# A change to a kernel

A Trainium2 kernel in raw Bass. Each change is traced through the code before it is run; then its result is given, and at the end why.

## The inputs

From the reference program:

~~~python
kernel_name = 'mk_flamingo_gated_d4_seqx_r8_b01a31'
~~~

The reference program's inputs, by name, type and shape:

~~~text
x: float32 [2, 512, 128]
ctx_768: float32 [2, 154, 96]
mask_1x1xSxS2_bk0: bool [1, 1, 512, 154]
g_xattn: float32 [4]
g_ffn: float32 [4]
L0_xattn_Wq: float32 [128, 1024]
L0_xattn_Wk: float32 [96, 1024]
L0_xattn_Wv: float32 [96, 1024]
L0_xattn_Wo: float32 [1024, 128]
L0_xattn_bo: float32 [128]
L0_ffn_weight: float32 [128, 128]
L0_ffn_bias: float32 [128]
L1_xattn_ln_gamma: float32 [128]
L1_xattn_ln_beta: float32 [128]
L1_xattn_Wq: float32 [128, 1024]
L1_xattn_Wkv: float32 [96, 2048]
L1_xattn_Wo: float32 [1024, 128]
L1_xattn_bo: float32 [128]
L1_ffn_sim_matrix: float32 [128, 16]
L1_ffn_gates: float32 [16]
L1_ffn_q_proj: float32 [16, 128, 64]
L1_ffn_k_proj: float32 [16, 128, 64]
L1_ffn_v_proj: float32 [16, 128, 64]
L1_ffn_o_proj: float32 [16, 64, 128]
L2_xattn_Wq: float32 [128, 128]
L2_xattn_Wk: float32 [128, 96]
L2_xattn_Wv: float32 [128, 96]
L2_xattn_Wo: float32 [128, 128]
L2_xattn_bo: float32 [128]
L2_ffn_shared_up: float32 [2, 64, 128]
L2_ffn_shared_down: float32 [2, 128, 64]
L2_ffn_routed_up: float32 [16, 64, 128]
L2_ffn_routed_down: float32 [16, 128, 64]
L2_ffn_router_w: float32 [16, 128]
L3_xattn_w_q: float32 [128, 128]
L3_xattn_b_q: float32 [128]
L3_xattn_w_k: float32 [96, 128]
L3_xattn_b_k: float32 [128]
L3_xattn_w_v: float32 [96, 128]
L3_xattn_b_v: float32 [128]
L3_xattn_w_o: float32 [128, 128]
L3_xattn_b_o: float32 [128]
L3_ffn_W_r: float32 [128, 128]
L3_ffn_W_k: float32 [128, 128]
L3_ffn_W_v: float32 [128, 128]
L3_ffn_mu_r: float32 [128]
L3_ffn_mu_k: float32 [128]
~~~

## The kernel

This version passes the check below. Parts that the changes do not touch are left out, as marked.

~~~python
import numpy as np
import concourse.bass as bass
from concourse import mybir
from concourse.alu_op_type import AluOpType as ALU
F32 = mybir.dt.float32
BF16 = mybir.dt.bfloat16
F16 = mybir.dt.float16
FP8 = mybir.dt.float8e4
U8 = mybir.dt.uint8
ACT = mybir.ActivationFunctionType
AX = mybir.AxisListType
P = 128
B, SEQ, C = 2, 512, 128
TILES = B * SEQ // P
TPB = SEQ // P
KEYS, KPAD = 154, 160
KREM = KPAD - P
CTX = 96
NE = 16
LN_EPS = 1e-5
LOWEST = -1e30
MASKED_ROW = 1e29
HEADS = [16, 16, 4, 16]
DIM = [64, 64, 32, 8]
UNITS = [h // 4 for h in HEADS]
UNIT0 = [TILES * sum(UNITS[:l]) for l in range(4)]
SCALE = [1.0 / float(np.sqrt(np.float32(d))) for d in DIM]
W128 = {}
W96 = {}
ROWS = {}
def _lay(table, items):
    at = 0
    for name, n in items:
        table[name] = (at, n)
        at += n
    return at
# ... lines 37 to 44 left out
GROUP_AT = [0]
for _g in W128_GROUPS:
    GROUP_AT.append(GROUP_AT[-1] + sum(n for _, n in _g))
GROUP_SHIFT = [0, 0, W128["wqT0"][0] - GROUP_AT[2], W128["wqT0"][0] + GROUP_AT[3] - GROUP_AT[2] - GROUP_AT[3]]
# ... lines 49 to 52 left out
NROWS = _lay(ROWS, [("g", 8), ("bo0", C), ("bo1", C), ("bo2", C), ("bo3", C), ("ffn_bias", C), ("gates", NE)])
def build(nc, x, w128, w96, rows, mask, cf32, cbf, out):
    def sb(name, shape, dt=F32):
        return nc.alloc_sbuf_tensor(name, shape, dt)
    sems = {}
    def sem(name):
        sems[name] = nc.alloc_semaphore(name)
        return sems[name]
    X = sb("X", [P, TILES, C])
    w128_sb = sb("w128_sb", [P, NW128_SB])
    w96_sb = sb("w96_sb", [P, NW96])
# ... lines 64 to 71 left out
    G = [sb(f"G{s}", [P, B, 16, KEYS]) for s in range(2)]
    VOM = [sb(f"VOM{s}", [P, B, 16, C]) for s in range(2)]
    VOR = [sb(f"VOR{s}", [P, B, 4, C]) for s in range(2)]
    KT = sb("KT", [P, 2, B, KPAD])
    VT = sb("VT", [P, 2, B, KPAD])
# ... lines 77 to 80 left out
    xn = sb("xn", [P, 2, C])
    xT = sb("xT", [P, 2, C])
    qT = sb("qT", [P, 2, C])
    E = sb("E", [P, 2, 4, KEYS])
    NM = sb("NM", [P, 2, 4, P])
    NR = sb("NR", [P, 2, 4, KREM])
# ... lines 87 to 90 left out
    PTM = sb("PTM", [P, 2, 4, P])
    PTR = sb("PTR", [P, 2, P])
# ... lines 93 to 98 left out
    YT = sb("YT", [P, B, 1 + SEQ])
# ... lines 100 to 113 left out
    bank = [nc.alloc_psum_tensor(f"bank{i}", [P, 512], F32) for i in range(8)]
    def w(name, n=None, off=0):
        at, size = W128[name]
        at += GROUP_SHIFT[max(i for i in range(4) if at >= GROUP_AT[i])]
        return w128_sb[:, at + off:at + off + (size if n is None else n)]
    def wc(name, n=None, off=0):
        at, size = W96[name]
        return w96_sb[0:CTX, at + off:at + off + (size if n is None else n)]
    at = W96["wk0"][0]
    ys, PC, PCT, ge = (w96_sb[:, at + i * 2 * SEQ:at + (i + 1) * 2 * SEQ].rearrange("p (s n) -> p s n", s=2) for i in range(4))
    def row(name):
        at, size = ROWS[name]
        return rows_sb[:, at:at + size]
    ident = cf_sb[:, 0:P]
    hm3 = cf_sb[:, P:P + 16]
    hm2 = cf_sb[:, P + 16:P + 20]
    identb = cb_sb[:, 0:P]
    causal = cb_sb[:, P:2 * P]
    sel1 = cb_sb[0:96, 2 * P:2 * P + NE * P].rearrange("p (e m) -> p e m", e=NE)
    sel2 = cb_sb[0:96, 2 * P + NE * P:].rearrange("p (e m) -> p e m", e=8)
    in_x, in_rows, in_c, in_mask, in_96 = (sem(n) for n in ("in_x", "in_rows", "in_c", "in_mask", "in_96"))
    in_w = [sem(f"in_w{i}") for i in range(4)]
    out_done = sem("out_done")
    names = ("setup_pool", "mask_ready", "tgh_ready", "tg_ready", "botg_ready", "w8_step", "w8_ready",
             "kv_psum", "kt_sb", "vt_sb", "g_psum", "g_sb", "vo_psum", "vom_sb", "vor_sb", "km_sb",
             "stats", "mvs", "ves", "rstds", "lnout", "xt_psum", "xt_sb", "q_psum", "q_sb",
             "scores", "rawmax", "negmax", "exps", "recips", "probs", "pt_psum", "ptm_sb", "ptr_sb", "pv", "xbias", "xupd",
             "f8", "f8b", "f8t_psum", "f8t_sb", "f0_psum", "f0_16", "f0_b",
             "y_psum", "y_sb", "sq", "sqs", "rns", "lg_psum", "gate", "gate_act", "rw_ready", "rwt_psum", "t3_step", "t3_ready",
             "r_psum", "ys_ready", "qkv_psum", "qkv_sb", "cs", "cmax", "cexp", "cnorm", "ct_psum", "ct_sb", "ca_psum", "cr", "adup_ready",
             "at_psum", "at_sb", "o_psum", "sim_sq", "sim_psum", "sim_ve", "sim_pw", "sim_ready", "sg_e", "sg_1", "sg_ready",
             "up_psum", "gelu_ready", "f3_a", "f3_b", "f3_rk", "f3_th", "f3_relu", "f3_k2", "f3_v", "f3_u")
    S = {n: sem(n) for n in names}
    def ln_index(phase, t, second=False):
        base = {"a0": 0, "f0": 8, "a1": 16, "f1": 32, "a2": 40, "f2": 48, "a3": 56, "f3": 64}[phase]
        return base + (2 * t + second if phase == "a1" else t)
    PHASES = ["a0", "f0", "a1", "f1", "a2", "f2", "a3", "f3"]
    def dve_ln_stats(dve, n, src):
        dve.bn_stats(st6[:, n % 2, :], src).then_inc(S["stats"], 1)
        dve.wait_ge(S["stats"], n + 1)
        dve.bn_aggr(mv[:, n % 2, :], st6[:, n % 2, :]).then_inc(S["mvs"], 1)
    def pool_ln(pool, n):
        pool.wait_ge(S["mvs"], n + 1)
        pool.tensor_scalar(ve[:, n % 2, :], mv[:, n % 2, 1:2], LN_EPS, 1.0, ALU.add, ALU.mult).then_inc(S["ves"], 1)
        pool.wait_ge(S["ves"], n + 1)
        pool.tensor_tensor(rstd[:, n % 2, :], ve[:, n % 2, :], half[:, :], ALU.pow).then_inc(S["rstds"], 1)
    def dve_ln_apply(dve, n, src, dst):
        dve.wait_ge(S["rstds"], n + 1)
        dve.tensor_scalar(dst, src, mv[:, n % 2, 0:1], rstd[:, n % 2, :], ALU.subtract, ALU.mult).then_inc(S["lnout"], 1)
    KV0 = [0, 8, 16, 17, 18]
    def pe_pre16(pe, l):
        g = G[l % 2]
        for blk in range(8):
            n = KV0[l] + blk
            if n >= 1:
                pe.wait_ge(S["kt_sb"], n)
                pe.wait_ge(S["vt_sb"], n)
            pe.matmul(bank[0][:, 0:B * KPAD], wc(f"wk{l}", 128, 128 * blk), wc("ctx"), start=True, stop=True)
            pe.matmul(bank[1][:, 0:B * KPAD], wc(f"wv{l}", 128, 128 * blk), wc("ctx"), start=True, stop=True).then_inc(S["kv_psum"], 1)
            pe.wait_ge(S["kt_sb"], n + 1)
            if n >= 1:
                pe.wait_ge(S["g_sb"], n)
            for j in range(2):
                r = slice(64 * j, 64 * j + 64)
                mm = pe.matmul(bank[2 + j][:, 0:B * KEYS], w(f"wqT{l}", 128, 128 * blk)[r, :], KT[r, n % 2, :, 0:KEYS],
                               start=True, stop=True)
            mm.then_inc(S["g_psum"], 1)
            pe.wait_ge(S["vt_sb"], n + 1)
            if n >= 1:
                pe.wait_ge(S["vom_sb"], n)
            if n >= 2 and blk % 2 == 0:
                pe.wait_ge(S["vor_sb"], n // 2)
            for j in range(2):
                r = slice(64 * j, 64 * j + 64)
                wo = w(f"wo{l}", 128, 128 * blk)[r, :]
                for b in range(B):
                    pe.matmul(bank[4 + 2 * j][:, b * C:(b + 1) * C], VT[r, n % 2, b, 0:P], wo, start=True, stop=True)
                    q = 32 * (2 * (blk % 2) + j)
                    mm = pe.matmul(bank[5 + 2 * j][q:q + 32, b * C:(b + 1) * C], VT[r, n % 2, b, P:KPAD], wo, start=True, stop=True)
            mm.then_inc(S["vo_psum"], 1)
    def act_pre16(act, l):
        for blk in range(8):
            n = KV0[l] + blk
            act.wait_ge(S["kv_psum"], n + 1)
            if n >= 2:
                act.wait_ge(S["g_psum"], n - 1)
            act.activation(KT[:, n % 2, :, :], bank[0][:, 0:B * KPAD].rearrange("p (b k) -> p b k", b=B), ACT.Copy, scale=SCALE[l]).then_inc(S["kt_sb"], 1)
            act.wait_ge(S["g_psum"], n + 1)
            for j in range(2):
                a = act.activation(G[l % 2][:, :, 2 * blk + j, :], bank[2 + j][:, 0:B * KEYS].rearrange("p (b k) -> p b k", b=B), ACT.Copy)
            a.then_inc(S["g_sb"], 1)
    def dve_pre16(dve, l):
        for blk in range(8):
            n = KV0[l] + blk
            dve.wait_ge(S["kv_psum"], n + 1)
            if n >= 2:
                dve.wait_ge(S["vo_psum"], n - 1)
            dve.tensor_copy(VT[:, n % 2, :, :], bank[1][:, 0:B * KPAD].rearrange("p (b k) -> p b k", b=B)).then_inc(S["vt_sb"], 1)
            dve.wait_ge(S["vo_psum"], n + 1)
            for j in range(2):
                last = dve.tensor_copy(VOM[l % 2][:, :, 2 * blk + j, :], bank[4 + 2 * j][:, 0:B * C].rearrange("p (b c) -> p b c", b=B))
            last.then_inc(S["vom_sb"], 1)
            if blk % 2:
                for h in range(4):
                    r = slice(32 * h, 32 * h + 32)
                    last = dve.tensor_copy(VOR[l % 2][r, :, blk // 2, :], bank[5 + 2 * (h % 2)][r, 0:B * C].rearrange("p (b c) -> p b c", b=B))
                last.then_inc(S["vor_sb"], 1)
    def pe_pre1(pe, l):
        n = KV0[l]
        pe.wait_ge(S["kt_sb"], n)
        pe.wait_ge(S["vt_sb"], n)
        if l == 2:
            pe.wait_ge(S["exps"], 2 + UNIT0[2])
            pe.wait_ge(S["ptm_sb"], UNIT0[2])
        pe.matmul(bank[0][:, 0:B * KPAD], wc(f"wk{l}"), wc("ctx"), start=True, stop=True)
        pe.matmul(bank[1][:, 0:B * KPAD], wc(f"wv{l}"), wc("ctx"), start=True, stop=True).then_inc(S["kv_psum"], 1)
        pe.wait_ge(S["vt_sb"], n + 1)
        pe.wait_ge(S["km_sb"], l - 1)
        for b in range(B):
            for g in range(UNITS[l]):
                k = KM0[l] + b * UNITS[l] + g
                pe.wait_ge(S["vom_sb"], 16 + k)
                pe.wait_ge(S["vor_sb"], 8 + k)
                wom = ge_wo(4 * g, 4)
                pe.matmul(bank[2][:, :], VT[:, n % 2, b, 0:P], wom, start=True, stop=True)
                for j in range(4):
                    mm = pe.matmul(bank[3][32 * j:32 * j + 32, 0:C], VT[:, n % 2, b, P:KPAD], ge_wo(4 * g + j, 1), start=True, stop=True)
                mm.then_inc(S["vo_psum"], 1)
    KM0 = [0, 0, 0, 2]
    def ge_wo(h, n):
        buf = (ys, PC, PCT, ge)[h // 4]
        return buf[:, 0, (h % 4) * C:(h % 4 + n) * C]
    def act_pre1(act, l):
        n = KV0[l]
        act.wait_ge(S["kv_psum"], n + 1)
        bias = w("bk3") if l == 3 else 0.0
        act.activation(KT[:, n % 2, :, :], bank[0][:, 0:B * KPAD].rearrange("p (b k) -> p b k", b=B), ACT.Identity,
                       bias=bias).then_inc(S["kt_sb"], 1)
    def dve_pre1(dve, l):
# ... lines 253 to 256 left out
        if l == 3:
            dve.tensor_scalar(VT[:, n % 2, :, :], vsrc, w("bv3"), None, ALU.add).then_inc(S["vt_sb"], 1)
        else:
            dve.tensor_copy(VT[:, n % 2, :, :], vsrc).then_inc(S["vt_sb"], 1)
        for g in range(UNITS[l]):
            last = dve.tensor_tensor(ge_wo(4 * g, 4).rearrange("p (h c) -> p h c", h=4),
                                     w(f"wo{l}").unsqueeze(1).to_broadcast([P, 4, C]),
                                     hm[:, 4 * g:4 * g + 4].unsqueeze(2).to_broadcast([P, 4, C]), ALU.mult)
        last.then_inc(S["km_sb"], 1)
        dve.wait_ge(S["kt_sb"], n + 1)
        for b in range(B):
            last = dve.tensor_tensor(G[l % 2][:, b, 0:HEADS[l], :],
                                     KT[:, n % 2, b, 0:KEYS].unsqueeze(1).to_broadcast([P, HEADS[l], KEYS]),
                                     hm.unsqueeze(2).to_broadcast([P, HEADS[l], KEYS]), ALU.mult)
        last.then_inc(S["g_sb"], 1)
        for b in range(B):
            for g in range(UNITS[l]):
                k = KM0[l] + b * UNITS[l] + g
                dve.wait_ge(S["vo_psum"], 16 + k + 1)
                dve.tensor_copy(VOM[l % 2][:, b, 4 * g:4 * g + 4, :], bank[2][:, :].rearrange("p (h c) -> p h c", h=4)).then_inc(S["vom_sb"], 1)
                dve.tensor_copy(VOR[l % 2][:, b, g, :], bank[3][:, 0:C]).then_inc(S["vor_sb"], 1)
    def sview(u):
        return [bank[2 * (u % 2) + i] for i in range(2)]
    def pe_scores(pe, l, t, g):
        u = UNIT0[l] + UNITS[l] * t + g
        a = TILES * l + t
        pe.wait_ge(S["exps"], u + 1)
        if g == 0:
            pe.wait_ge(S["q_sb"] if l >= 2 else S["xt_sb"], (a + 1) if l < 2 else (a - 2 * TILES + 1))
            if t == 0:
                pe.wait_ge(S["g_sb"], KV0[l + 1])
                if l == 1:
                    pe.wait_ge(S["mask_ready"], 1)
        lhs = (qT if l >= 2 else xT)[:, t % 2, :]
        for i in range(2):
            dst = sview(u)[i][:, 0:2 * KEYS]
            h = 4 * g + 2 * i
            mm = pe.matmul(dst, lhs, G[l % 2][:, t // TPB, h:h + 2, :], start=True, stop=(l != 1))
            if l == 1:
                mm = pe.matmul(dst, identb, maskb[:, t % TPB, :].unsqueeze(1).to_broadcast([P, 2, KEYS]),
                               start=False, stop=True)
        mm.then_inc(S["scores"], 1)
    def dve_max(dve, l, t, g):
        u = UNIT0[l] + UNITS[l] * t + g
        dve.wait_ge(S["scores"], u + 1)
        dve.wait_ge(S["exps"], u + 1)
        for i in range(2):
            last = dve.tensor_reduce((nmr if l == 1 else nm)[:, u % 2, 2 * i:2 * i + 2],
                                     sview(u)[i][:, 0:2 * KEYS].rearrange("p (h k) -> p h k", h=2), AX.X, ALU.max, negate=True)
        if l == 1:
            last.then_inc(S["rawmax"], 1)
            dve.wait_ge(S["rawmax"], u - UNIT0[1] + 1)
            last = dve.tensor_scalar(nm[:, u % 2, :], nmr[:, u % 2, :], MASKED_ROW, None, ALU.min)
        last.then_inc(S["negmax"], 1)
    def act_exp(act, l, t, g):
        u = UNIT0[l] + UNITS[l] * t + g
        act.wait_ge(S["negmax"], u + 1)
        if u >= 2:
            act.wait_ge(S["probs"], u - 1)
        for j in range(4):
            a = act.activation(E[:, u % 2, j, 0:KEYS], sview(u)[j // 2][:, (j % 2) * KEYS:(j % 2 + 1) * KEYS], ACT.Exp,
                               bias=nm[:, u % 2, j:j + 1], accum_out=rs[:, u % 2, j:j + 1])
        a.then_inc(S["exps"], 1)
    def dve_norm(dve, l, t, g):
        u = UNIT0[l] + UNITS[l] * t + g
        dve.wait_ge(S["exps"], u + 3)
        dve.reciprocal(rr[:, u % 2, :], rs[:, u % 2, :]).then_inc(S["recips"], 1)
        dve.wait_ge(S["recips"], u + 1)
        dve.wait_ge(S["pt_psum"], u + 1)
        r = rr[:, u % 2, :].unsqueeze(2)
        dve.tensor_tensor(NM[:, u % 2, :, :], E[:, u % 2, :, 0:P], r.to_broadcast([P, 4, P]), ALU.mult)
        dve.tensor_tensor(NR[:, u % 2, :, 0:KEYS - P], E[:, u % 2, :, P:KEYS], r.to_broadcast([P, 4, KEYS - P]), ALU.mult).then_inc(S["probs"], 1)
    def pe_turn(pe, l, t, g):
        u = UNIT0[l] + UNITS[l] * t + g
        pe.wait_ge(S["probs"], u + 1)
        pe.wait_ge(S["ptm_sb"], u + 2)
        pe.wait_ge(S["ptr_sb"], u + 2)
        for j in range(4):
            pe.transpose(bank[4][:, j * P:(j + 1) * P], NM[:, u % 2, j, :], ident)
        pe.transpose(bank[5][:, 0:P], NR[:, u % 2, :, :], ident).then_inc(S["pt_psum"], 1)
    def act_ptm(act, l, t, g):
        u = UNIT0[l] + UNITS[l] * t + g
        act.wait_ge(S["pt_psum"], u + 3)
        act.wait_ge(S["pv"], u + 1)
        act.activation(PTM[:, u % 2, :, :], bank[4][:, :].rearrange("p (j q) -> p j q", j=4), ACT.Copy).then_inc(S["ptm_sb"], 1)
    def dve_ptr(dve, l, t, g):
        u = UNIT0[l] + UNITS[l] * t + g
        dve.wait_ge(S["pt_psum"], u + 3)
        dve.wait_ge(S["pv"], u + 1)
        dve.tensor_copy(PTR[:, u % 2, :], bank[5][:, 0:P]).then_inc(S["ptr_sb"], 1)
    def pe_pv(pe, l, t, g):
        u = UNIT0[l] + UNITS[l] * t + g
        a = TILES * l + t
        if g == 0:
            pe.wait_ge(S["xupd"], XUPD[l] + t + 2)
            if t == 0:
                pe.wait_ge(S["vom_sb"], [8, 16, 18, 26][l])
                pe.wait_ge(S["vor_sb"], [4, 8, 10, 18][l])
        pe.wait_ge(S["ptm_sb"], u + 3)
        pe.wait_ge(S["ptr_sb"], u + 3)
        o = bank[7][:, 0:C]
        for j in range(4):
            pe.matmul(o, PTM[:, u % 2, j, :], VOM[l % 2][:, t // TPB, 4 * g + j, :], start=(g == 0 and j == 0), stop=False)
        pe.matmul(o, PTR[:, u % 2, :], VOR[l % 2][:, t // TPB, g, :], start=False, stop=(g == UNITS[l] - 1)).then_inc(S["pv"], 1)
    XUPD = [0, 16, 26, 36]
    XDONE = {"a0": 10, "f0": 18, "a1": 26, "f1": 28, "a2": 36, "f2": 38, "a3": 46}
    def pool_xbias(pool, l, t):
        n = ln_index(f"a{l}", t)
        pool.wait_ge(S["lnout"], n + 1)
        if l == 0 and t == 0:
            pool.wait_ge(S["botg_ready"], 4)
        pool.tensor_tensor(X[:, t, :], X[:, t, :], bo_tg[:, l, :], ALU.add).then_inc(S["xbias"], 1)
    def dve_xupd(dve, l, t):
        a = TILES * l + t
        dve.wait_ge(S["pv"], 2 + UNIT0[l] + UNITS[l] * (t + 1))
        dve.wait_ge(S["xbias"], a + 1)
        dve.scalar_tensor_tensor(X[:, t, :], bank[7][:, 0:C], tg[:, l:l + 1], X[:, t, :],
                                 ALU.mult, ALU.add).then_inc(S["xupd"], 1)
    def xready(l, t):
        if l == 0:
            return None
        if l == 1:
            return XDONE["a0"] + t + 1
        return XDONE[f"a{l - 1}"] + t // TPB + 1
    def dve_a_stats(dve, l, t):
        if xready(l, t):
            dve.wait_ge(S["xupd"], xready(l, t))
        elif t == 0:
            dve.wait_ge(in_x, 16)
        dve_ln_stats(dve, ln_index(f"a{l}", t), X[:, t, :])
    def dve_a_apply(dve, l, t):
        n = ln_index(f"a{l}", t)
        a = TILES * l + t
        dve.wait_ge(S["xt_psum"], a + 1)
        dve_ln_apply(dve, n, X[:, t, :], xn[:, t % 2, :])
        if l == 1:
            dve.wait_ge(S["lnout"], n + 1)
            dve_ln_stats(dve, n + 1, xn[:, t % 2, :])
            dve_ln_apply(dve, n + 1, xn[:, t % 2, :], xn[:, t % 2, :])
    def pool_a(pool, l, t):
        n = ln_index(f"a{l}", t)
        pool_ln(pool, n)
        if l == 1:
            pool_ln(pool, n + 1)
        pool_xbias(pool, l, t)
    def pe_xT(pe, l, t):
        n = ln_index(f"a{l}", t, second=(l == 1))
        a = TILES * l + t
        pe.wait_ge(S["lnout"], n + 1)
        if a >= 1:
            pe.wait_ge(S["xt_sb"], a)
        if a > 2 * TILES:
            pe.wait_ge(S["q_sb"], a - 2 * TILES)
        pe.transpose(bank[6][:, 0:P], xn[:, t % 2, :], ident).then_inc(S["xt_psum"], 1)
    def act_xT(act, l, t):
        a = TILES * l + t
        act.wait_ge(S["xt_psum"], a + 3)
        if l < 2:
            if a >= 2:
                act.wait_ge(S["scores"], UNIT0[l] + UNITS[l] * t - UNITS[l] if t >= 1 else UNIT0[l] - UNITS[l - 1])
        elif a - 2 * TILES >= 2:
            act.wait_ge(S["q_psum"], a - 2 * TILES - 1)
        src = bank[6][:, 0:P]
        if l == 1:
            act.activation(xT[:, t % 2, :], src, ACT.Identity, bias=w("beta"), scale=w("gamma")).then_inc(S["xt_sb"], 1)
        else:
            act.activation(xT[:, t % 2, :], src, ACT.Copy).then_inc(S["xt_sb"], 1)
    def pe_q(pe, l, t):
        pe.wait_ge(S["xt_sb"], TILES * l + t + 1)
        pe.matmul(bank[6][:, 0:P], w(f"wq{l}"), xT[:, t % 2, :], start=True, stop=True).then_inc(S["q_psum"], 1)
    def act_q(act, l, t):
        q = TILES * (l - 2) + t
        act.wait_ge(S["q_psum"], q + 1)
        if q >= 2:
            act.wait_ge(S["scores"], UNIT0[l] + UNITS[l] * (t - 1) if t >= 1 else UNIT0[l] - UNITS[l - 1])
        src = bank[6][:, 0:P]
        if l == 3:
            act.activation(qT[:, t % 2, :], src, ACT.Identity, bias=bq_s[:, :], scale=SCALE[l]).then_inc(S["q_sb"], 1)
        else:
            act.activation(qT[:, t % 2, :], src, ACT.Copy, scale=SCALE[l]).then_inc(S["q_sb"], 1)
    bq_s = sb("bq_s", [P, 1])
    def units(l):
        return [(t, g) for t in range(TILES) for g in range(UNITS[l])]
    def attention(l, eng, kind):
        us = units(l)
        n = len(us)
        per = UNITS[l]
        def prep(t, part):
            if t >= TILES:
                return
            if kind == "dve" and part == 0:
                dve_a_stats(eng, l, t)
            if kind == "pool" and part == 0:
                pool_a(eng, l, t)
            if kind == "dve" and part == 1:
                dve_a_apply(eng, l, t)
            if kind == "pe" and part == 2:
                pe_xT(eng, l, t)
            if kind == "act" and part == 2:
                act_xT(eng, l, t)
            if kind == "pe" and part == 3 and l >= 2:
                pe_q(eng, l, t)
            if kind == "act" and part == 3 and l >= 2:
                act_q(eng, l, t)
        for part in range(4):
            prep(0, part)
        for i in range(n + 3):
            if 3 <= i and kind == "dve" and us[i - 3][1] == per - 1:
                dve_xupd(eng, l, us[i - 3][0])
            if 1 <= i <= n and kind == "dve":
                dve_norm(eng, l, *us[i - 1])
            if 2 <= i <= n + 1:
                if kind == "dve":
                    dve_ptr(eng, l, *us[i - 2])
                if kind == "act":
                    act_ptm(eng, l, *us[i - 2])
            if i < n:
                t, g = us[i]
                if kind == "pe":
                    pe_scores(eng, l, t, g)
                if kind == "dve":
                    dve_max(eng, l, t, g)
                if kind == "act":
                    act_exp(eng, l, t, g)
                if per == 1:
                    for part in range(4):
                        prep(t + 1, part)
                else:
                    prep(t + 1, g)
            if 2 <= i <= n + 1 and kind == "pe":
                pe_pv(eng, l, *us[i - 2])
            if 1 <= i <= n and kind == "pe":
                pe_turn(eng, l, *us[i - 1])
    def dve_f0(dve):
        for t in range(TILES):
            n = ln_index("f0", t)
            dve.wait_ge(S["xupd"], 2 + t + 1)
            dve_ln_stats(dve, n, X[:, t, :])
            dve_ln_apply(dve, n, X[:, t, :], xn[:, t % 2, :])
            dve.wait_ge(S["lnout"], n + 1)
            dve.tensor_copy(x8[:, t % 2, :], xn[:, t % 2, :], saturate=False).then_inc(S["f8"], 1)
            dve.wait_ge(S["f8"], t + 1)
            if t >= 2:
                dve.wait_ge(S["f8t_psum"], t - 1)
            dve.tensor_copy(x8b[:, t % 2, :], x8[:, t % 2, :]).then_inc(S["f8b"], 1)
            if t >= 1:
                dve_f0_out(dve, t - 1)
        dve_f0_out(dve, TILES - 1)
    def dve_f0_out(dve, t):
        dve.wait_ge(S["f0_psum"], t + 1)
        dve.tensor_copy(u16[:, t % 2, :], bank[2 + t % 2][:, 0:C]).then_inc(S["f0_16"], 1)
        dve.wait_ge(S["f0_16"], t + 1)
        dve.tensor_tensor(ub[:, t % 2, :], u16[:, t % 2, :], row("ffn_bias"), ALU.add).then_inc(S["f0_b"], 1)
        dve.wait_ge(S["f0_b"], t + 1)
        dve.scalar_tensor_tensor(X[:, t, :], ub[:, t % 2, :], tg[:, 4:5], X[:, t, :], ALU.mult, ALU.add).then_inc(S["xupd"], 1)
    f0T = [bank[i][:, 0:64].bitcast(BF16) for i in range(2)]
    def pe_f0(pe):
        pe.wait_ge(S["w8_ready"], 1)
        pe.wait_ge(S["exps"], 2 + UNIT0[1])
        for t in range(TILES):
            pe.wait_ge(S["f8b"], t + 1)
            if t >= 2:
                pe.wait_ge(S["f8t_sb"], t - 1)
            pe.transpose(f0T[t % 2], x8b[:, t % 2, :], identb).then_inc(S["f8t_psum"], 1)
            pe.wait_ge(S["f8t_sb"], t + 1)
            if t >= 2:
                pe.wait_ge(S["f0_16"], t - 1)
            pe.matmul(bank[2 + t % 2][:, 0:C], x8T[:, t % 2, :], w8T[:, :], start=True, stop=True).then_inc(S["f0_psum"], 1)
    def act_f0(act):
        for t in range(TILES):
            act.wait_ge(S["f8t_psum"], t + 1)
            if t >= 2:
                act.wait_ge(S["f0_psum"], t - 1)
            act.activation(x8T[:, t % 2, :], f0T[t % 2], ACT.Copy).then_inc(S["f8t_sb"], 1)
    FB = {"f1": 0, "f2": 1, "f3": 2}
    def dve_y(dve, f, b):
        for i in range(TPB):
# ... lines 534 to 536 left out
            if i == 0:
                dve.wait_ge(S["xupd"], XDONE[{"f1": "a1", "f2": "a2", "f3": "a3"}[f]] - TILES + TPB * (b + 1))
            dve_ln_stats(dve, n, X[:, t, :])
            if k >= 2:
# ... lines 541 to 544 left out
    def pe_y(pe, f, b):
        for i in range(TPB):
            t = TPB * b + i
            k = TILES * FB[f] + t
            pe.wait_ge(S["lnout"], ln_index(f, t) + 1)
            if k >= 2:
                pe.wait_ge(S["y_sb"], k - 1)
            pe.transpose(bank[6 + t % 2][:, 0:P], xn[:, t % 2, :], ident).then_inc(S["y_psum"], 1)
    def act_y(act, f, b):
        for i in range(TPB):
            t = TPB * b + i
            k = TILES * FB[f] + t
            if f == "f1":
                act.wait_ge(S["lnout"], ln_index(f, t) + 1)
                if k >= 1:
                    act.wait_ge(S["sq"], k)
                act.activation(ub[:, 0, :], xn[:, t % 2, :], ACT.Square, accum_out=ss[:, b, i, :]).then_inc(S["sq"], 1)
            act.wait_ge(S["y_psum"], k + 1)
            act.activation(YT[:, b, 1 + i * P:1 + (i + 1) * P], bank[6 + t % 2][:, 0:P], ACT.Copy).then_inc(S["y_sb"], 1)
    ss = sb("ss", [P, B, TPB, 1])
    sse = sb("sse", [P, B, TPB, 1])
    rn = sb("rn", [P, B, TPB, 1])
    def pe_logits(pe, f, b, weights):
        k = TILES * FB[f] + TPB * (b + 1)
        pe.wait_ge(S["y_sb"], k)
        m = 2 * FB[f] + b
        if m >= 1:
            pe.wait_ge(S["rw_ready"], m)
        for i in range(TPB):
            mm = pe.matmul(bank[0][:, i * NE:(i + 1) * NE], YT[:, b, 1 + i * P:1 + (i + 1) * P], weights, start=True, stop=True)
        mm.then_inc(S["lg_psum"], 1)
    def pe_rwT(pe, m):
        pe.wait_ge(S["rw_ready"], m + 1)
        if m >= 1:
            pe.wait_ge(S["t3_ready"], m)
        for i in range(TPB):
            mm = pe.transpose(bank[1][0:NE, i * P:(i + 1) * P], gt[7][:, i, :], ident)
        mm.then_inc(S["rwt_psum"], 1)
    def dve_t3(dve, m, reads):
        dve.wait_ge(S["rwt_psum"], m + 1)
# ... lines 585 to 597 left out
    def pool_f1_norm(pool, b):
        pool.wait_ge(S["sq"], TPB * (b + 1))
        pool.tensor_scalar(sse[:, b, :, 0], ss[:, b, :, 0], 1e-24, 1.0, ALU.max, ALU.mult).then_inc(S["sqs"], 1)
        pool.wait_ge(S["sqs"], b + 1)
        pool.tensor_tensor(rn[:, b, :, 0], sse[:, b, :, 0], half4[:, :], ALU.pow).then_inc(S["rns"], 1)
# ... lines 603 to 605 left out
        def link(ins):
            step[0] += 1
            ins.then_inc(S["gate"], 1)
            dve.wait_ge(S["gate"], step[0])
# ... lines 610 to 635 left out
    def act_gate1(act, b):
        act.wait_ge(S["gate"], 13 * b + 3)
        act.activation(gt[1][:, :, :], gt[6][:, :, :], ACT.Exp).then_inc(S["gate_act"], 1)
    R1 = NE + 8
    def rbank(r):
        return bank[2 + r % 2]
    def pe_select(pe, r, sel, t3):
        pe.wait_ge(S["t3_ready"], t3)
        if r >= 2:
            pe.wait_ge(S["ys_ready"], r - 1)
        pe.matmul(rbank(r)[:, :], sel, T3[:, :], start=True, stop=True).then_inc(S["r_psum"], 1)
    def pe_f1_qkv(pe, b):
        r0 = R1 * b
        pe_select(pe, r0, sel1[:, 0, :], b + 1)
        for e in range(NE):
# ... lines 651 to 655 left out
            for i in range(TPB):
                mm = pe.matmul(bank[5][:, i * 64:(i + 1) * 64], y[:, i * P:(i + 1) * P], w("v", 64, 64 * e),
                               start=(e == 0 and i == 0), stop=(e == NE - 1), skip_group_check=True)
            mm.then_inc(S["qkv_psum"], 1)
    def dve_f1_ys(dve, b):
        for e in range(NE):
            r = R1 * b + e
            dve.wait_ge(S["r_psum"], r + 1)
            if NE * b + e >= 2:
                dve.wait_ge(S["qkv_psum"], NE * b + e - 1)
            dve.tensor_tensor(ys[:, e % 2, :], YT[:, b, 1:], rbank(r)[:, :], ALU.mult).then_inc(S["ys_ready"], 1)
        dve.wait_ge(S["qkv_psum"], NE * (b + 1))
        dve.tensor_scalar(q1[:, :], bank[4][0:64, :], 0.125, None, ALU.mult)
        dve.tensor_copy(k1[:, :], bank[4][64:128, :])
        dve.tensor_copy(v1[:, :, :], bank[5][:, 0:TPB * 64].rearrange("p (t d) -> p t d", t=TPB)).then_inc(S["qkv_sb"], 1)
    def pe_f1_scores(pe, b, i):
        k = TPB * b + i
        pe.wait_ge(S["qkv_sb"], b + 1)
        if k >= 1:
            pe.wait_ge(S["cexp"], k)
        pe.matmul(bank[0][:, 0:(i + 1) * P], q1[:, i * P:(i + 1) * P], k1[:, 0:(i + 1) * P], start=True, stop=False)
        pe.matmul(bank[0][:, i * P:(i + 1) * P], identb, causal, start=False, stop=True).then_inc(S["cs"], 1)
# ... lines 678 to 708 left out
    def act_f1_attn(act, b):
        for i in range(TPB):
# ... lines 711 to 717 left out
            if k >= 2:
                act.wait_ge(S["ca_psum"], k - 1)
            act.activation(PCT[:, k % 2, 0:(i + 1) * P], bank[1][:, 0:(i + 1) * P], ACT.Copy).then_inc(S["ct_sb"], 1)
            act.wait_ge(S["at_psum"], k + 1)
            act.activation(aT[:, i * P:(i + 1) * P], bank[6][:, 0:P], ACT.Copy).then_inc(S["at_sb"], 1)
    def pe_expand(pe, r0, t3, block, o_before, first_up=None):
        pass
    def pe_f1_out(pe, b):
        r0 = R1 * b + NE
        pe_select(pe, r0, sel2[:, 0, :], b + 1)
        for e in range(8):
# ... lines 729 to 731 left out
            if e == 0 and b >= 1:
                pe.wait_ge(S["xupd"], XDONE["a1"] + b)
            for i in range(TPB):
                mm = pe.matmul(bank[5][:, i * C:(i + 1) * C], ys[:, e % 2, i * P:(i + 1) * P], w("o", 128, 128 * e),
                               start=(e == 0 and i == 0), stop=(e == 7), skip_group_check=True)
            mm.then_inc(S["o_psum"], 1)
    def dve_f1_out(dve, b):
        for e in range(8):
            r = R1 * b + NE + e
            dve.wait_ge(S["r_psum"], r + 1)
            if e == 0:
                dve.wait_ge(S["at_sb"], TPB * (b + 1))
            if e >= 2:
                dve.wait_ge(S["o_psum"], 8 * b + e - 1)
            dve.tensor_tensor(ys[:, e % 2, :], aT[:, :], rbank(r)[:, :], ALU.mult).then_inc(S["ys_ready"], 1)
        dve.wait_ge(S["o_psum"], 8 * (b + 1))
        dve_xupd_batch(dve, b, 5)
    def dve_xupd_batch(dve, b, gate, src=5):
        dve.scalar_tensor_tensor(X[:, TPB * b:TPB * (b + 1), :], bank[src][:, :].rearrange("p (t c) -> p t c", t=TPB),
                                 tg[:, gate:gate + 1], X[:, TPB * b:TPB * (b + 1), :], ALU.mult, ALU.add).then_inc(S["xupd"], 1)
    def dve_gate2(dve, b):
        m = 2 + b
        step = [26 + 6 * b]
        def link(ins):
            step[0] += 1
            ins.then_inc(S["gate"], 1)
            dve.wait_ge(S["gate"], step[0])
# ... lines 759 to 771 left out
        for i in range(TPB):
            last = dve.match_replace(gt[3][:, i, :], mr[:, i, :], gt[2][:, i, :], 0.0)
        last.then_inc(S["cnorm"], 1)
        dve.wait_ge(S["cnorm"], b + 1)
        dve.tensor_tensor(gt[7][:, :, :], gt[2][:, :, :], gt[3][:, :, :], ALU.subtract).then_inc(S["rw_ready"], 1)
    def act_gate2(act, b):
        act.wait_ge(S["gate"], 26 + 6 * b + 2)
        act.activation(gt[1][:, :, :], gt[0][:, :, :], ACT.Exp).then_inc(S["gate_act"], 1)
    R2 = 2 * R1
    NUP = 9
    def pe_f2(pe, b):
        def up(k):
            n = NUP * b + k
            if n >= 2:
                pe.wait_ge(S["gelu_ready"], n - 1)
            pe.matmul(bank[6 + n % 2][:, :], w("up", 128, 128 * k), YT[:, b, 1:], start=True, stop=True).then_inc(S["up_psum"], 1)
        def down(k):
            n = NUP * b + k
# ... lines 790 to 797 left out
            for i in range(TPB):
                mm = pe.matmul(bank[5][:, i * C:(i + 1) * C], src[:, i * P:(i + 1) * P], w("down", 128, 128 * k),
                               start=(k == 0 and i == 0), stop=(k == NUP - 1), skip_group_check=True)
            mm.then_inc(S["o_psum"], 1)
        up(0)
        for k in range(NUP):
# ... lines 804 to 807 left out
    def act_f2(act, b):
        for k in range(NUP):
            n = NUP * b + k
            act.wait_ge(S["up_psum"], n + 1)
            if n >= 2:
                p = n - 2
                if p % NUP == 0:
                    act.wait_ge(S["o_psum"], 16 + p + 1)
                else:
                    act.wait_ge(S["ys_ready"], R2 + 8 * (p // NUP) + p % NUP)
            act.activation(ge[:, n % 2, :], bank[6 + n % 2][:, :], ACT.Gelu).then_inc(S["gelu_ready"], 1)
    def dve_f2(dve, b):
        for k in range(1, NUP):
            r = R2 + 8 * b + k - 1
            dve.wait_ge(S["r_psum"], r + 1)
            dve.wait_ge(S["gelu_ready"], NUP * b + k + 1)
            q = 8 * b + k - 1
            if q >= 2:
                dve.wait_ge(S["o_psum"], 16 + NUP * ((q - 2) // 8) + (q - 2) % 8 + 2)
            dve.tensor_tensor(ys[:, q % 2, :], ge[:, (NUP * b + k) % 2, :], rbank(r)[:, :], ALU.mult).then_inc(S["ys_ready"], 1)
        dve.wait_ge(S["o_psum"], 16 + NUP * (b + 1))
        dve_xupd_batch(dve, b, 6)
    omr = sb("omr", [P, 2])
    def dve_f3_mix(dve, b):
        dve.wait_ge(S["y_sb"], 2 * TILES + TPB * (b + 1))
        if b >= 1:
            dve.wait_ge(S["f3_rk"], b)
        dve.tensor_scalar(PC[:, 0, :], YT[:, b, 0:SEQ], omr[:, 0:1], None, ALU.mult)
        dve.tensor_scalar(PC[:, 1, :], YT[:, b, 0:SEQ], omr[:, 1:2], None, ALU.mult).then_inc(S["f3_a"], 1)
        dve.wait_ge(S["f3_a"], b + 1)
        dve.scalar_tensor_tensor(ys[:, 0, :], YT[:, b, 1:], w("muR"), PC[:, 0, :], ALU.mult, ALU.add)
        dve.scalar_tensor_tensor(ys[:, 1, :], YT[:, b, 1:], w("muK"), PC[:, 1, :], ALU.mult, ALU.add).then_inc(S["f3_b"], 1)
    def pe_f3(pe, b):
# ... lines 841 to 844 left out
        for i in range(TPB):
            mm = pe.matmul(bank[1][:, i * C:(i + 1) * C], ys[:, 0, i * P:(i + 1) * P], w("wr"), start=True, stop=True)
        mm.then_inc(S["f3_rk"], 1)
        pe.wait_ge(S["f3_k2"], b + 1)
        if b >= 1:
            pe.wait_ge(S["f3_u"], b)
        for i in range(TPB):
            mm = pe.matmul(bank[2][:, i * C:(i + 1) * C], ge[:, 1, i * P:(i + 1) * P], w("wv"), start=True, stop=True)
        mm.then_inc(S["f3_v"], 1)
    def act_f3(act, b):
        act.wait_ge(S["f3_rk"], b + 1)
        if b >= 1:
            act.wait_ge(S["f3_k2"], b)
        act.activation(ge[:, 0, :], bank[0][:, :], ACT.Relu)
        if b >= 1:
            act.wait_ge(S["f3_u"], b)
        act.activation(PCT[:, 0, :], bank[1][:, :], ACT.Tanh, scale=0.5).then_inc(S["f3_relu"], 1)
    def dve_f3_out(dve, b):
        dve.wait_ge(S["f3_relu"], b + 1)
        if b >= 1:
            dve.wait_ge(S["f3_v"], b)
        dve.tensor_tensor(ge[:, 1, :], ge[:, 0, :], ge[:, 0, :], ALU.mult).then_inc(S["f3_k2"], 1)
        dve.wait_ge(S["f3_v"], b + 1)
        dve.scalar_tensor_tensor(PCT[:, 1, :], PCT[:, 0, :], 1.0, bank[2][:, :], ALU.add, ALU.mult).then_inc(S["f3_u"], 1)
        dve.wait_ge(S["f3_u"], b + 1)
        dve.scalar_tensor_tensor(X[:, TPB * b:TPB * (b + 1), :], PCT[:, 1, :].rearrange("p (t c) -> p t c", t=TPB),
                                 tgh[:, :], X[:, TPB * b:TPB * (b + 1), :], ALU.mult, ALU.add).then_inc(S["xupd"], 1)
    tgh = sb("tgh", [P, 1])
    wt = [sb(f"wt{i}", [P, C]) for i in range(4)]
    wf = [sb(f"wf{i}", [P, C], FP8) for i in range(2)]
    with nc.Block() as block:
        @block.sync
        def _(sp):
            def load(i):
                at, to, shift = GROUP_AT[i], GROUP_AT[i + 1], GROUP_SHIFT[i]
                sp.dma_start(w128_sb[:, at + shift:to + shift], w128[:, at:to]).then_inc(in_w[i], 16)
            sp.dma_start(w96_sb[0:CTX, :], w96).then_inc(in_96, 16)
            load(0)
            sp.dma_start(X[:, :, :], x.rearrange("b (t p) c -> p (b t) c", p=P)).then_inc(in_x, 16)
            load(1)
            load(3)
            sp.wait_ge(S["g_psum"], 16)
            sp.wait_ge(S["vo_psum"], 16)
            load(2)
            for b in range(B):
                sp.wait_ge(S["xupd"], XDONE["a3"] + b + 1)
                sp.dma_start(out.rearrange("b (t p) c -> p (b t) c", p=P)[:, TPB * b:TPB * (b + 1), :],
                             X[:, TPB * b:TPB * (b + 1), :]).then_inc(out_done, 16)
            sp.wait_ge(out_done, 16 * B)
        @block.gpsimd
        def _(pool):
            pool.memset(half[:, :], -0.5)
            pool.memset(half4[:, :], -0.5)
            pool.memset(NR[:, :, :, :], 0.0)
# ... lines 899 to 922 left out
        def _(act):
            act.dma_start(rows_sb[:, :], rows.to_broadcast([P, NROWS])).then_inc(in_rows, 16)
            act.dma_start(cf_sb[:, :], cf32).then_inc(in_c, 16)
            act.dma_start(cb_sb[:, :], cbf.bitcast(BF16)).then_inc(in_c, 16)
            act.dma_start(mask_u8[:, :, :], mask.rearrange("(t p) k -> p t k", p=P)).then_inc(in_mask, 16)
            act.sem_inc(S["exps"], 2)
            act.sem_inc(S["ptm_sb"], 2)
            act.wait_ge(in_rows, 16)
            act.activation(tg[:, :], row("g"), ACT.Tanh).then_inc(S["tg_ready"], 1)
            act.activation(sg[:, :], row("gates"), ACT.Exp, scale=-1.0).then_inc(S["sg_e"], 1)
# ... lines 933 to 954 left out
        def _(dve):
            dve.sem_inc(S["ptr_sb"], 2)
            dve.sem_inc(S["xupd"], 2)
            dve.wait_ge(in_mask, 16)
            dve.tensor_scalar(maskb[:, :, :], mask_u8[:, :, :], -LOWEST, LOWEST, ALU.mult, ALU.add).then_inc(S["mask_ready"], 1)
            dve.wait_ge(S["tg_ready"], 1)
            for l in range(4):
                dve.tensor_scalar(bo_tg[:, l, :], row(f"bo{l}"), tg[:, l:l + 1], None, ALU.mult).then_inc(S["botg_ready"], 1)
            dve.tensor_scalar(tgh[:, :], tg[:, 7:8], 0.5, None, ALU.mult).then_inc(S["tgh_ready"], 1)
            dve.wait_ge(S["sg_e"], 1)
            dve.tensor_scalar(wt[2][:, 0:NE], sg[:, :], 1.0, None, ALU.add).then_inc(S["sg_1"], 1)
            dve.wait_ge(S["sg_1"], 1)
            dve.reciprocal(sg[:, :], wt[2][:, 0:NE]).then_inc(S["sg_ready"], 1)
            w8 = [0]
            def step(ins):
                w8[0] += 1
                ins.then_inc(S["w8_step"], 1)
                dve.wait_ge(S["w8_step"], w8[0])
            dve.wait_ge(in_w[0], 16)
            step(dve.tensor_scalar(wt[0][:, :], w("ffn0T"), 240.0, -240.0, ALU.min, ALU.max))
            step(dve.tensor_copy(wf[0][:, :], wt[0][:, :], saturate=False))
# ... lines 976 to 989 left out
            attention(1, dve, "dve")
            dve.wait_ge(in_w[2], 16)
            dve.tensor_tensor(wt[1][:, 0:NE], w("sim"), w("sim"), ALU.mult).then_inc(S["sim_sq"], 1)
            dve.memset(wt[0][:, :], 1.0).then_inc(S["sim_sq"], 1)
            dve.wait_ge(S["sim_psum"], 1)
            dve.memset(wt[3][:, 0:NE], -0.5)
            dve.tensor_scalar(wt[2][:, 0:NE], bank[0][:, 0:NE], 1e-24, None, ALU.max).then_inc(S["sim_ve"], 1)
            dve.wait_ge(S["sim_pw"], 1)
            dve.tensor_tensor(simN[:, :], simN[:, :], w("sim"), ALU.mult).then_inc(S["sim_ready"], 1)
            for b in range(B):
# ... lines 1000 to 1004 left out
                dve_f1_out(dve, b)
            dve.wait_ge(in_w[3], 16)
            dve.memset(mr[:, :, :], -1.0)
            dve.tensor_scalar(omr[:, 0:1], w("muR"), -1.0, 1.0, ALU.mult, ALU.add)
# ... lines 1009 to 1013 left out
            for b in range(B):
                dve_y(dve, "f2", b)
                dve_gate2(dve, b)
                dve_t3(dve, 2 + b, R2 + 8 * b)
                dve_f2(dve, b)
            attention(3, dve, "dve")
            for b in range(B):
                dve_y(dve, "f3", b)
                dve_f3_mix(dve, b)
                dve_f3_out(dve, b)
        @block.tensor
        def _(pe):
            pe.sem_inc(S["pt_psum"], 2)
            pe.sem_inc(S["pv"], 2)
            pe.sem_inc(S["xt_psum"], 2)
            pe.wait_ge(in_96, 16)
            pe.wait_ge(in_w[0], 16)
            pe.wait_ge(in_c, 32)
            pe_pre16(pe, 0)
            pe.wait_ge(in_w[1], 16)
            pe_pre16(pe, 1)
            attention(0, pe, "pe")
            pe_f0(pe)
            attention(1, pe, "pe")
            pe.wait_ge(S["sim_sq"], 2)
            pe.matmul(bank[0][:, 0:NE], wt[0][:, :], wt[1][:, 0:NE], start=True, stop=True).then_inc(S["sim_psum"], 1)
            pe.wait_ge(S["sim_ready"], 1)
            for b in range(B):
                pe_y(pe, "f1", b)
                pe_logits(pe, "f1", b, simN[:, :])
                pe_rwT(pe, b)
                pe_f1_qkv(pe, b)
                for i in range(TPB):
                    pe_f1_scores(pe, b, i)
                    pe_f1_rest(pe, b, i)
                pe_f1_out(pe, b)
# ... lines 1050 to 1090 left out
    w96 = np.concatenate([c96[n] for n in W96], 1)
# ... lines 1092 to 1110 left out
def kernel(**inputs):
    import concourse.bacc as bacc
    from concourse.bass_utils import run_bass_kernel_spmd
    nc = bacc.Bacc("TRN2", target_bir_lowering=False, num_devices=1)
    arrays = {k: np.ascontiguousarray(v) for k, v in layout(inputs).items()}
    args = {k: nc.dram_tensor(f"in_{k}", v.shape, mybir.dt.from_np(v.dtype), kind="ExternalInput").ap()
            for k, v in arrays.items()}
    out = nc.dram_tensor("out_x", (B, SEQ, C), F32, kind="ExternalOutput").ap()
    build(nc, out=out, **args)
    r = run_bass_kernel_spmd(nc, [{f"in_{k}": v for k, v in arrays.items()}], core_ids=[0])
    return r.results[0]["out_x"]
~~~

## The check

Each version is built for the chip and then run in the instruction-level simulator with its race detector on. The run must end, and the outputs must be finite and agree with the reference within bounds. A version can fail by a data race, a semaphore race, a deadlock, NaN or inf, wrong values, a read of memory that it has not written, or a refusal by the build. The simulator fills memory that was never written with NaN and refuses most reads of bytes that still belong to an earlier tile. The race detector takes semaphore waits and drains, with what follows from them, as order. Queue order serves between TensorE's matmuls and transposes, except in the row-tile case below; on another engine it does not order a compute instruction's write after an earlier compute instruction's read, whatever the distance. It also counts as data races, when nothing orders them, two engines on one PSUM bank and 32-partition quadrant, reads included; two matmuls from different row tiles of one tiling mode into one bank and quadrant; and two Pool instructions in which different Q7 cores both read or both write the same 16 partitions, the cores being counted from each operand's start partition. A wait on an engine's compute instruction covers its earlier compute instructions. Most reads of SBUF or PSUM bytes last written under another tensor's name are refused, padding included.

## Change 1, to the kernel above

~~~diff
--- before.py
+++ after.py
@@ -131,7 +131,8 @@
     causal = cb_sb[:, P:2 * P]
     sel1 = cb_sb[0:96, 2 * P:2 * P + NE * P].rearrange("p (e m) -> p e m", e=NE)
     sel2 = cb_sb[0:96, 2 * P + NE * P:].rearrange("p (e m) -> p e m", e=8)
-    in_x, in_rows, in_c, in_mask, in_96 = (sem(n) for n in ("in_x", "in_rows", "in_c", "in_mask", "in_96"))
+    in_x, in_rows, in_c, in_mask = (sem(n) for n in ("in_x", "in_rows", "in_c", "in_mask"))
+    in_96 = [sem(f"in_96{i}") for i in range(2)]
     in_w = [sem(f"in_w{i}") for i in range(4)]
     out_done = sem("out_done")
     names = ("setup_pool", "mask_ready", "tgh_ready", "tg_ready", "botg_ready", "w8_step", "w8_ready",
@@ -162,14 +163,18 @@
         dve.tensor_scalar(dst, src, mv[:, n % 2, 0:1], rstd[:, n % 2, :], ALU.subtract, ALU.mult).then_inc(S["lnout"], 1)
     KV0 = [0, 8, 16, 17, 18]
     def pe_pre16(pe, l):
-        g = G[l % 2]
-        for blk in range(8):
+        def kv(blk):
             n = KV0[l] + blk
             if n >= 1:
                 pe.wait_ge(S["kt_sb"], n)
                 pe.wait_ge(S["vt_sb"], n)
             pe.matmul(bank[0][:, 0:B * KPAD], wc(f"wk{l}", 128, 128 * blk), wc("ctx"), start=True, stop=True)
             pe.matmul(bank[1][:, 0:B * KPAD], wc(f"wv{l}", 128, 128 * blk), wc("ctx"), start=True, stop=True).then_inc(S["kv_psum"], 1)
+        pe.wait_ge(in_96[l], 16)
+        kv(0)
+        pe.wait_ge(in_w[l], 16)
+        for blk in range(8):
+            n = KV0[l] + blk
             pe.wait_ge(S["kt_sb"], n + 1)
             if n >= 1:
                 pe.wait_ge(S["g_sb"], n)
@@ -178,18 +183,24 @@
                 mm = pe.matmul(bank[2 + j][:, 0:B * KEYS], w(f"wqT{l}", 128, 128 * blk)[r, :], KT[r, n % 2, :, 0:KEYS],
                                start=True, stop=True)
             mm.then_inc(S["g_psum"], 1)
+            if blk + 1 < 8:
+                kv(blk + 1)
             pe.wait_ge(S["vt_sb"], n + 1)
             if n >= 1:
                 pe.wait_ge(S["vom_sb"], n)
             if n >= 2 and blk % 2 == 0:
                 pe.wait_ge(S["vor_sb"], n // 2)
-            for j in range(2):
-                r = slice(64 * j, 64 * j + 64)
-                wo = w(f"wo{l}", 128, 128 * blk)[r, :]
-                for b in range(B):
+            for b in range(B):
+                for j in range(2):
+                    r = slice(64 * j, 64 * j + 64)
+                    wo = w(f"wo{l}", 128, 128 * blk)[r, :]
                     pe.matmul(bank[4 + 2 * j][:, b * C:(b + 1) * C], VT[r, n % 2, b, 0:P], wo, start=True, stop=True)
+            for b in range(B):
+                for j in range(2):
+                    r = slice(64 * j, 64 * j + 64)
                     q = 32 * (2 * (blk % 2) + j)
-                    mm = pe.matmul(bank[5 + 2 * j][q:q + 32, b * C:(b + 1) * C], VT[r, n % 2, b, P:KPAD], wo, start=True, stop=True)
+                    mm = pe.matmul(bank[5 + 2 * j][q:q + 32, b * C:(b + 1) * C], VT[r, n % 2, b, P:KPAD],
+                                   w(f"wo{l}", 128, 128 * blk)[r, :], start=True, stop=True)
             mm.then_inc(S["vo_psum"], 1)
     def act_pre16(act, l):
         for blk in range(8):
@@ -202,6 +213,12 @@
             for j in range(2):
                 a = act.activation(G[l % 2][:, :, 2 * blk + j, :], bank[2 + j][:, 0:B * KEYS].rearrange("p (b k) -> p b k", b=B), ACT.Copy)
             a.then_inc(S["g_sb"], 1)
+            if blk % 2:
+                act.wait_ge(S["vo_psum"], n + 1)
+                for h in range(4):
+                    r = slice(32 * h, 32 * h + 32)
+                    last = act.activation(VOR[l % 2][r, :, blk // 2, :], bank[5 + 2 * (h % 2)][r, 0:B * C].rearrange("p (b c) -> p b c", b=B), ACT.Copy)
+                last.then_inc(S["vor_sb"], 1)
     def dve_pre16(dve, l):
         for blk in range(8):
             n = KV0[l] + blk
@@ -213,11 +230,6 @@
             for j in range(2):
                 last = dve.tensor_copy(VOM[l % 2][:, :, 2 * blk + j, :], bank[4 + 2 * j][:, 0:B * C].rearrange("p (b c) -> p b c", b=B))
             last.then_inc(S["vom_sb"], 1)
-            if blk % 2:
-                for h in range(4):
-                    r = slice(32 * h, 32 * h + 32)
-                    last = dve.tensor_copy(VOR[l % 2][r, :, blk // 2, :], bank[5 + 2 * (h % 2)][r, 0:B * C].rearrange("p (b c) -> p b c", b=B))
-                last.then_inc(S["vor_sb"], 1)
     def pe_pre1(pe, l):
         n = KV0[l]
         pe.wait_ge(S["kt_sb"], n)
@@ -392,7 +404,9 @@
         if l == 1:
             dve.wait_ge(S["lnout"], n + 1)
             dve_ln_stats(dve, n + 1, xn[:, t % 2, :])
-            dve_ln_apply(dve, n + 1, xn[:, t % 2, :], xn[:, t % 2, :])
+    def dve_a_apply2(dve, l, t):
+        if l == 1:
+            dve_ln_apply(dve, ln_index("a1", t) + 1, xn[:, t % 2, :], xn[:, t % 2, :])
     def pool_a(pool, l, t):
         n = ln_index(f"a{l}", t)
         pool_ln(pool, n)
@@ -422,9 +436,13 @@
         else:
             act.activation(xT[:, t % 2, :], src, ACT.Copy).then_inc(S["xt_sb"], 1)
     def pe_q(pe, l, t):
+        if l < 2:
+            return
         pe.wait_ge(S["xt_sb"], TILES * l + t + 1)
         pe.matmul(bank[6][:, 0:P], w(f"wq{l}"), xT[:, t % 2, :], start=True, stop=True).then_inc(S["q_psum"], 1)
     def act_q(act, l, t):
+        if l < 2:
+            return
         q = TILES * (l - 2) + t
         act.wait_ge(S["q_psum"], q + 1)
         if q >= 2:
@@ -441,52 +459,46 @@
         us = units(l)
         n = len(us)
         per = UNITS[l]
-        def prep(t, part):
-            if t >= TILES:
-                return
-            if kind == "dve" and part == 0:
-                dve_a_stats(eng, l, t)
-            if kind == "pool" and part == 0:
-                pool_a(eng, l, t)
-            if kind == "dve" and part == 1:
-                dve_a_apply(eng, l, t)
-            if kind == "pe" and part == 2:
-                pe_xT(eng, l, t)
-            if kind == "act" and part == 2:
-                act_xT(eng, l, t)
-            if kind == "pe" and part == 3 and l >= 2:
-                pe_q(eng, l, t)
-            if kind == "act" and part == 3 and l >= 2:
-                act_q(eng, l, t)
-        for part in range(4):
-            prep(0, part)
-        for i in range(n + 3):
-            if 3 <= i and kind == "dve" and us[i - 3][1] == per - 1:
-                dve_xupd(eng, l, us[i - 3][0])
-            if 1 <= i <= n and kind == "dve":
-                dve_norm(eng, l, *us[i - 1])
-            if 2 <= i <= n + 1:
-                if kind == "dve":
-                    dve_ptr(eng, l, *us[i - 2])
-                if kind == "act":
-                    act_ptm(eng, l, *us[i - 2])
-            if i < n:
-                t, g = us[i]
-                if kind == "pe":
-                    pe_scores(eng, l, t, g)
-                if kind == "dve":
-                    dve_max(eng, l, t, g)
-                if kind == "act":
-                    act_exp(eng, l, t, g)
-                if per == 1:
-                    for part in range(4):
-                        prep(t + 1, part)
-                else:
-                    prep(t + 1, g)
-            if 2 <= i <= n + 1 and kind == "pe":
-                pe_pv(eng, l, *us[i - 2])
-            if 1 <= i <= n and kind == "pe":
-                pe_turn(eng, l, *us[i - 1])
+        def prep(i):
+            t, part = (i // 4 + 1, i % 4) if per == 4 else (None, None)
+            for p in ([part] if per == 4 else (3, 2, 1, 0)):
+                tile = t if per == 4 else i + 4 - p
+                if 0 <= tile < TILES:
+                    if kind == "dve":
+                        (dve_a_stats, dve_a_apply, dve_a_apply2, nothing)[p](eng, l, tile)
+                    if kind == "pool" and p == 0:
+                        pool_a(eng, l, tile)
+                    if kind == "pe":
+                        ((nothing, nothing, nothing, pe_xT) if l == 1 else (nothing, nothing, pe_xT, pe_q))[p](eng, l, tile)
+                    if kind == "act":
+                        ((nothing, nothing, nothing, act_xT) if l == 1 else (nothing, nothing, act_xT, act_q))[p](eng, l, tile)
+        for i in range(-4, n + 4):
+            if kind != "dve":
+                prep(i)
+            if kind == "pe":
+                if 0 <= i < n:
+                    pe_scores(eng, l, *us[i])
+                if 2 <= i < n + 2:
+                    pe_turn(eng, l, *us[i - 2])
+                if 3 <= i < n + 3:
+                    pe_pv(eng, l, *us[i - 3])
+            if kind == "act":
+                if 3 <= i < n + 3:
+                    act_ptm(eng, l, *us[i - 3])
+                if 0 <= i < n:
+                    act_exp(eng, l, *us[i])
+            if kind == "dve":
+                if 4 <= i and us[i - 4][1] == per - 1:
+                    dve_xupd(eng, l, us[i - 4][0])
+                if 3 <= i < n + 3:
+                    dve_ptr(eng, l, *us[i - 3])
+                if 0 <= i < n:
+                    dve_max(eng, l, *us[i])
+                if 1 <= i < n + 1:
+                    dve_norm(eng, l, *us[i - 1])
+                prep(i)
+    def nothing(eng, l, t):
+        pass
     def dve_f0(dve):
         for t in range(TILES):
             n = ln_index("f0", t)
@@ -878,8 +890,10 @@
             def load(i):
                 at, to, shift = GROUP_AT[i], GROUP_AT[i + 1], GROUP_SHIFT[i]
                 sp.dma_start(w128_sb[:, at + shift:to + shift], w128[:, at:to]).then_inc(in_w[i], 16)
-            sp.dma_start(w96_sb[0:CTX, :], w96).then_inc(in_96, 16)
+            first = W96["wk1"][0]
+            sp.dma_start(w96_sb[0:CTX, 0:first], w96[:, 0:first]).then_inc(in_96[0], 16)
             load(0)
+            sp.dma_start(w96_sb[0:CTX, first:], w96[:, first:]).then_inc(in_96[1], 16)
             sp.dma_start(X[:, :, :], x.rearrange("b (t p) c -> p (b t) c", p=P)).then_inc(in_x, 16)
             load(1)
             load(3)
@@ -1026,12 +1040,9 @@
             pe.sem_inc(S["pt_psum"], 2)
             pe.sem_inc(S["pv"], 2)
             pe.sem_inc(S["xt_psum"], 2)
-            pe.wait_ge(in_96, 16)
-            pe.wait_ge(in_w[0], 16)
+            pe_pre16(pe, 0)
+            pe_pre16(pe, 1)
             pe.wait_ge(in_c, 32)
-            pe_pre16(pe, 0)
-            pe.wait_ge(in_w[1], 16)
-            pe_pre16(pe, 1)
             attention(0, pe, "pe")
             pe_f0(pe)
             attention(1, pe, "pe")
~~~

### Trace

1. Hunks in order.
 - `in_96` becomes a list of two semaphores.
 - `pe_pre16`: `kv(blk)` is split out. `kv(blk+1)` goes between the G and VO matmuls, and the VO matmuls become two loops (banks 4/6, then 5/7).
 - `act_pre16` gains the VOR copies and `vor_sb`; `dve_pre16` loses them.
 - The second `a1` apply moves to `dve_a_apply2`.
 - `pe_q`/`act_q` return early for l<2.
 - `attention` is rewritten: `range(-4, n + 4)`, new `prep`, turn at lag 2, PV and PT copies at lag 3, `xupd` at lag 4.
 - The w96 load is cut at `W96["wk1"][0]`.
 - PE waits for `in_w` and `in_96` inside `pe_pre16`, and for `in_c` after it.

2. Split load. `kv(0)` at l=0 reads `wk0`, `wv0` and `ctx` after `in_96[0]`. The order of W96 is in the left-out lines 37-52, so whether `ctx` and `wv0` precede `wk1` is not shown. `at = W96["wk0"][0]` with four 1024-column buffers fits wk0, wv0, wk1, wv1 in a row. Nothing printed contradicts the cut. At l=1 `in_96[1]` is waited before `kv(0)`, and `pe_pre1` follows on the same queue. `in_w[l]` precedes the first `w(...)` of each l. `ident` is first used in `attention`, after `in_c` 32.

3. Pre16 order on PE: kv(0), G0, kv(1), VO0, G1, kv(2), VO1, and so on. Does kv(1) overwrite bank 0 or 1 too early? It waits `kt_sb` 1 and `vt_sb` 1, so both readers have finished block 0. KT(n) waits `g_psum` n-1, so G(n-2) has read that slot. VT(n) waits `vo_psum` n-1, so VO(n-2) has. For n=8, kv waits `kt_sb` 8 and `vt_sb` 8, both reached in block 7 without later help.

4. Could ACT's new wait stall the chain? At blk=1 ACT has done KT1 and G1, then waits `vo_psum` 2. PE's VO1 needs `vt_sb` 2 and `vom_sb` 1, both from DVE. DVE's VT1 needs `kv_psum` 2, issued before VO0. VO2 waits `vor_sb` 1, while G2 waits `kt_sb` 3, which ACT gives after VOR(0). KT2 needs `kv_psum` 3, and kv(2) stands before VO1. The chain moves. At blk=15, `vo_psum` 16 comes from PE's last VO, which needs only `vt_sb` 16, `vom_sb` 15 and nothing further from ACT.

5. Banks 5 and 7. Blk even writes q=0 (bank 5) and 32 (bank 7); odd writes 64 and 96. ACT reads after the odd block's `vo_psum`; the next even block waits `vor_sb` n//2. DVE reads banks 4 and 6 meanwhile, which are other banks. Row tile j=0 writes only banks 2, 4, 5 and j=1 only 3, 6, 7, so the reordered loops put no two row tiles into one bank. `last.then_inc` on the fourth copy covers the earlier three. ACT may read PSUM and write fp32 to SBUF; h's partitions 32h match on both sides.

6. `vor_sb` now has two incrementing engines. ACT makes 1..8; DVE's first is in `dve_pre1`, after `vo_psum` 17. PE issues that VO only after `pe.wait_ge(S["vor_sb"], 8 + k)` with k=0. All eight ACT increments therefore precede DVE's ninth. The later waits 10 and 18 meet only DVE increments.

7. Is ACT's last read of banks 5/7 ordered before attention 0 rewrites them? l=0 waits only `vor_sb` 4. Bank 5: turn(0) waits `probs` 1, which follows `exps` 3, which is exp(0). Bank 7: pv(0) waits `ptm_sb` 3, an ACT copy. ACT's main sequence is partly left out (lines 933-954); with pre16 ahead of attention, those waits cover the VOR reads. Bank 6 is covered by `lnout` 1 from DVE, and banks 2/3 by `xt_sb` 1.

8. Rotation by index, removing the initial 2s. scores(u) needs exp(u-2), so two slots over banks 0-3 hold. turn(u) needs ptm(u-1) and ptr(u-1) for the single banks 4 and 5. ptm(u) needs pv(u-2) for PTM. norm(u) needs turn(u-2) for NM/NR. exp(u) needs norm(u-2) for E and rs. recip(u) overwrites rr after exp(u), which followed norm(u-2). nm is written after exp(u-2). Every dependence is in the waits, whatever the new lag.

9. Deadlock, trip i. PE: scores(i) needs ACT trip i-2; turn(i-2) needs norm(i-2) from DVE trip i-1, and ptm/ptr(i-3) from trip i; pv(i-3) the same. ACT trip i: ptm(i-3) needs turn(i-3) of PE trip i-1; exp(i) needs max(i). DVE trip i: ptr(i-3) needs PE trip i-1; max(i) needs scores(i), which PE issues before turn(i-2); norm(i-1) needs exp(i-1) and turn(i-3). No edge turns back.
 At the ends, i=n+1 gives the last turn, n+2 the last pv, ptm and ptr, n+3 the last xupd; each index stays in `us`.

10. Bank 7: pv of tile t+1 (l=0) falls on trip 4t+7 and waits xupd(t). DVE does that first on trip 4t+7, waiting for pv(4t+3) from PE trip 4t+6. For l=2, pv(t) is at t+3 and xupd(t-1) also at t+3, waiting for pv(t-1) at t+2. Base 26+t+2 equals the 28 increments before a2, plus t.

11. `prep` with per=4: i=-4..-1 give tile 0 parts 0..3 (Python floor division); i=28..31 give tile 8, skipped. DVE part 1 applies at the end of trip i-1, and PE part 2 transposes at the start of trip i. For l=1, the second apply is part 2 and `pe_xT` part 3. The pool does both `pool_ln` calls and then `xbias`; mvs n+2 arrives in part 1. `lnout` indices stay 16+2t, 16+2t+1 in sequence. The in-place write to xn follows the `stats` wait, which covers bn_stats' read.

12. `prep` with per=1 (l=2): DVE at trip i applies tile i+3 before the stats of tile i+4, so mv and rstd keep two slots: aggr(n) follows a `stats` wait covering apply(n-2). Apply of i+3 waits for xT(i+1), on PE trip i-1. PE trip i does `pe_q(i+1)` and then `pe_xT(i+2)`. The latter waits `q_sb` i+2, that is q(i+1), done first by ACT's prep(i). Bank 6 thus alternates safely. qT: act_q(i+1) waits for scores(i-1), already issued on PE trip i-1. xT tile i+2 waits for q(i).

13. Phase borders. `pe_f0` waits `exps` 34, after all score reads. `pe_pre1(2)` waits `exps` 66. act_xT at l=1, t=0 waits `scores` 28, tile 6's last. act_q at l=3, t=0 waits 71. All lie in finished phases. `nothing` is bound before `attention` is called.

14. The forecast is a pass. The riskiest access is ACT's VOR read of banks 5/7 against later PE writes; `pe.wait_ge(S["vor_sb"], n // 2)` and then the ACT-fed `probs` and `ptm_sb` waits close it. The remaining doubt is the unseen W96 order and the unseen ACT and DVE main sequences.

Verdict before the run: it passes the check (chance of passing: 85 in 100).

### Result

The version passed the check.

## Why change 1 passed

A near version deadlocked:

~~~text
DeadlockException: Deadlock detected!
simulate(): machine quiescent with 17 timeline(s) still parked — deadlock:
  core 0 I-176: parked on SemWait { wait: SyncWait { sync_type: semaphore, id: 127, ant_name: Some("mvs"), wait_mode: sem_ge_imm, wait_value: Some(21), wait_reg: None }, receive_overhead_ns: 35 }
  core 0 I-2672: parked on SemWait { wait: SyncWait { sync_type: semaphore, id: 135, ant_name: Some("scores"), wait_mode: sem_ge_imm, wait_value: Some(35), wait_reg: None }, receive_overhead_ns: 11 }
[cut]
~~~

From that version to this one (the hunks that bear on the fault; 10 others are left out):

~~~diff
--- before.py
+++ after.py
@@ -458,7 +470,7 @@
                         pool_a(eng, l, tile)
                     if kind == "pe":
-                        (nothing, nothing, pe_xT, pe_q)[p](eng, l, tile)
+                        ((nothing, nothing, nothing, pe_xT) if l == 1 else (nothing, nothing, pe_xT, pe_q))[p](eng, l, tile)
                     if kind == "act":
-                        (nothing, nothing, act_xT, act_q)[p](eng, l, tile)
+                        ((nothing, nothing, nothing, act_xT) if l == 1 else (nothing, nothing, act_xT, act_q))[p](eng, l, tile)
         for i in range(-4, n + 4):
             if kind != "dve":
~~~

It could most easily have broken at layer 1's transpose, the one with two layer norms. `for i in range(-4, n + 4)` runs `prep` first in a trip on PE but last on DVE, and `dve_a_apply2` is DVE's part 2. The line that keeps it right is `((nothing, nothing, nothing, pe_xT) if l == 1 else (nothing, nothing, pe_xT, pe_q))[p]`.

The near version had `pe_xT` in part 2 for every layer. In layer 1, trip 2, PE would begin with `pe_xT` of tile 1, waiting for `lnout` 20. DVE gives that in `dve_a_apply2` at the end of trip 2, after `dve_max(34)`, which waits for `scores` 35. PE issues `pe_scores(34)` only after the transpose: a cycle.

The message shows the `scores` 35 wait. PE's wait is cut off, so that end is likely. The `mvs` 21 wait is Pool, ahead at tile 2, whose first statistics DVE reaches in trip 4; it is a follower.

Tile 0 escaped, since its part 2 falls in trip -2, where DVE has no `dve_max`. In part 3, PE transposes tile 1 in trip 3, after DVE's trip 2. The rule comes from the code: each queue runs in order, and a wait needs its producer ahead of any wait on what the waiter issues after that wait.

On a chip. No chip run of this version is shown, and a pass in the simulator leaves that open.

The trace in hindsight. The forecast was right. Step 11 decided it: the second apply in part 2 and `pe_xT` in part 3, with DVE finishing a part one trip before PE starts the next. Step 9 laid out the trip order that makes this matter, though it left the `prep` edges to later steps. Step 14 ranked the VOR copies as riskiest; the near version broke at the transpose instead.

Recounted: `exps` 34 and 66, `scores` 28 and 71, `vor_sb` 8, 10 and 18.

Steps 2 and 7 leaned on left-out lines, the W96 order and ACT's main sequence. The pass settles both for the simulator.

To carry over. When a loop is re-pipelined with one helper placed first in the trip on one engine and last on another, check for each layer variant that, where the producing engine's trip waits for work that the consuming engine issues after the consuming part, the producing part lies in an earlier trip than the consuming part, in a steady trip and not only in the prologue.
